# A change to a kernel

A Trainium2 kernel in raw Bass. Each change is traced through the code before it is run; then its result is given, and at the end why.

## The inputs

The reference program's inputs, by name, type and shape:

~~~text
x: float32 [8192, 128]
adj: int32 [8192, 8192]
L0_gnn_W: float32 [128, 128]
L0_gnn_a: float32 [256, 1]
L1_gnn_W: float32 [128, 128]
L1_gnn_a: float32 [64, 1]
L1_gnn_gamma: float32 [128]
L1_gnn_beta: float32 [128]
L2_gnn_W: float32 [128, 128]
L2_gnn_b: float32 [128]
L3_gnn_W_w: float32 [128, 128]
L3_gnn_W_b: float32 [128]
L3_gnn_a: float32 [256, 1]
~~~

## The kernel

This version passes the check below. Parts that the changes do not touch are left out, as marked.

~~~python
import concourse.bass as bass
from concourse import mybir
from contextlib import ExitStack
from math import exp
F32 = mybir.dt.float32
F16 = mybir.dt.float16
F8 = mybir.dt.float8e5
I32 = mybir.dt.int32
U8 = mybir.dt.uint8
U16 = mybir.dt.uint16
ALU = mybir.AluOpType
ACT = mybir.ActivationFunctionType
AX = mybir.AxisListType
RMAX = bass.bass_isa.ReduceOp.max
P = 128
BW = 2048
BANK = 512
SLOTS = 4
QR = 4
CAP = 80.0
EPS = 1e-5
CODE_SCALE = 40.0
CODE_BIAS = 0.4054651 - CODE_SCALE
BIT_GT0 = 5
BIT_EQ1 = 1
BIT_2_M7 = 13
MR = 2
PLACES = {
    "attention": {"project_1": 0, "project_2": 3, "project_3": 6, "residual_1": 4, "residual_2": 7,
                  "residual_3": 10, "mean_rows_a": 12, "mean_rows_b": 14, "means_0": 16, "deviations_0a": 17,
                  "deviations_0b": 19, "scales_0": 22, "normalize_0a": 23, "normalize_0b": 25, "store": 27,
                  "finish_0": 28, "split": 30},
    "mask": {"project_1": 0, "project_2": 2, "project_3": 4, "residual_1": 4, "residual_2": 6,
             "residual_3": 8, "mean_rows_a": 9, "mean_rows_b": 9, "means_0": 10, "deviations_0a": 11,
             "deviations_0b": 11, "scales_0": 13, "normalize_0a": 14, "normalize_0b": 14, "own_norm": 16,
             "means_1": 17, "deviations_1a": 17, "deviations_1b": 17, "scales_1": 20, "normalize_1a": 21,
             "normalize_1b": 21, "put": 15, "s2": 16, "turn": 14, "turned": 17, "s1_rows": 18, "s1_stored": 19,
             "finish_0": 17, "finish_1": 23, "split": 23},
    "tail": {"put": 0, "turn": 0, "turned": 4, "s1_rows": 4, "s1_stored": 8, "finish_0": 6},
    "mean_0": {"mean": 17, "mean_copied": 22},
# ... lines 41 to 43 left out
PLACES_OF_TURN = {"attention": QR * SLOTS, "mask": QR * SLOTS // 2}
GT = 3
EB = 3
PROJECTIONS = 3
SPLIT = 4096.0
def graph_layers(nc, x, x_t, adj, w0, w0_t, a0, w1, gamma, beta, w2_t, b2, w3, w3_t, a3, b3, out):
    N, D = x.shape
    NT = N // P
    NB = N // BW
    BT = BW // P
    NQ = NT // SLOTS
    TURNS = NQ // QR
    BK = BW // BANK
    NG = -(-BT // GT)
    with ExitStack() as ctx:
        def sb(name, shape, dt):
            return ctx.enter_context(nc.sbuf_tensor(name, shape, dt))
        def sem(name):
            return ctx.enter_context(nc.semaphore(name))
        code_dram = nc.dram_tensor("code_dram", [NB * NT, P, BW], U8, kind="Internal").ap()
        code_quads = code_dram.rearrange("(n s) p w -> n p s w", s=SLOTS)
        x_in = sb("x_in", [P, NT, D], F32)
# ... lines 66 to 70 left out
        prob = sb("prob", [P, SLOTS, BW], F32)
# ... lines 72 to 83 left out
        sq3 = sq[:, :].rearrange("p (t d) -> p t d", d=D)
        x_t_sb = [prob[:, 3, :], res[:, :, :].rearrange("p t d -> p (t d)"), sq[:, :], sums_t[:, :]]
# ... lines 86 to 88 left out
        ones = sb("ones", [P, P], F32)
        s2_row = sb("s2_row", [P, D], F32)
        eps_c = sb("eps_c", [P, 1], F32)
        minus_1 = sb("minus_1", [P, 1], F32)
# ... lines 93 to 96 left out
        w_tr = [prob[:, 2, n * D:(n + 1) * D] for n in range(2)]
        gamma_b = sb("gamma_b", [P, D], F32)
        beta_b = sb("beta_b", [P, D], F32)
        a_cols = sb("a_cols", [P, 4], F32)
        b3_col = sb("b3_col", [P, 1], F32)
        b2_row = sb("b2_row", [1, D], F32)
        b3_wide = prob[:, 2, 2 * D:3 * D]
        a2_wide = prob[:, 2, 3 * D:4 * D]
        b3_b = sb("b3_b", [P, D], F32)
        sv0 = sb("sv0", [P, 2], F32)
        c3 = sb("c3", [P, 1], F32)
        s_nat = sb("s_nat", [P, NT, 2], F32)
        x_part = sb("x_part", [P, NB, D], F32)
        mean_b = sb("mean_b", [P, D], F32)
# ... lines 111 to 114 left out
        v_nat = sb("v_nat", [P, NT], F32)
        v_mean = sb("v_mean", [P, NT], F32)
        den = sb("den", [P, 4, BT], F32)
        s2_rel = den[:, :, :].rearrange("p a t -> p (a t)")
        stat = sb("stat", [P, 5, BT], F32)
        acc = ctx.enter_context(nc.psum_tensor("acc", [P, BK, BANK], F32))
        epi = [ctx.enter_context(nc.psum_tensor(f"epi{n}", [P, BANK], F32)) for n in range(EB)]
        small = ctx.enter_context(nc.psum_tensor("small", [P, BANK], F32))
        banks = [e[:, :] for e in epi] + [small[:, :]]
        SNAT = small[:, 16:16 + 2 * BT].rearrange("p (t c) -> p t c", c=2)
        MEAN = small[:, 128:256]
        COL = small[:, 256:257]
        weights_in = sem("weights_in")
        x_loaded = sem("x_loaded")
        x_t_in = [sem(f"x_t_in{n}") for n in range(4)]
        consts_ready = sem("consts_ready")
        fold_ready = sem("fold_ready")
        fold_products = sem("fold_products")
        s1_wide_ready = sem("s1_wide_ready")
        weights_ready = sem("weights_ready")
        h_ready = sem("h_ready")
        h_used = sem("h_used")
        s0_ready = sem("s0_ready")
        s0_used = sem("s0_used")
# ... lines 139 to 145 left out
        def of(layer, name):
            key = f"l{layer}_{name}"
            if key not in named:
                named[key] = sem(key)
            return named[key]
        LAYERS = (0, 1, 2, 3)
        ATTENTION = {0: 0.01, 3: 0.2}
        MEAN_ROWS = (0, 1, 3)
        LAYER_NORMS = {0: 1, 1: 2, 2: 1, 3: 1}
        def is_at(index, n):
            return isinstance(index, int) and index == n
        def kind(layer):
            return "attention" if layer in ATTENTION else "mask"
        def nothing():
            pass
        NOTHING = [nothing] * (QR * SLOTS)
        def at_places(layer, items):
            per_turn = PLACES_OF_TURN[kind(layer)]
            late = [[] for _ in range(max([place for place, _ in items] + [0]) // per_turn * per_turn + per_turn)]
            for place, piece in items:
                late[place].append(piece)
            return [(lambda those=those: [piece() for piece in those]) for those in late]
        def items(where, pieces):
            return [(PLACES[where][name], piece) for name, piece in pieces.items() if name in PLACES[where]]
        def placed(layer, pieces):
            return at_places(layer, items(kind(layer), pieces))
        def run(pieces, but=()):
            for name, piece in pieces.items():
                if name not in but:
                    piece()
        def blocks(eng, layer, quad, first_late, pieces, peel_last=False):
            per_turn = PLACES_OF_TURN[kind(layer)]
            per_quad = per_turn // QR
            def turn_of(ib, turn, late):
                for c in range(QR):
                    quad(ib, turn, c, late[c * per_quad:(c + 1) * per_quad])
# ... lines 182 to 199 left out
        def _(sp):
            for dst, src in ((w_raw[:, 0, :], w0), (w_tr[0], w0_t), (w_raw[:, 1, :], w1), (w_raw[:, 2, :], w2_t),
                             (w_raw[:, 3, :], w3), (w_tr[1], w3_t), (a_cols[:, 0:2], a0), (a_cols[:, 2:4], a3),
                             (b3_col[:, :], b3.rearrange("(d a) -> d a", a=1)),
                             (b2_row[:, :], b2.rearrange("(a d) -> a d", a=1)),
                             (b3_b[:, :], b3.partition_broadcast(P)),
                             (gamma_b[:, :], gamma.partition_broadcast(P)),
                             (beta_b[:, :], beta.partition_broadcast(P))):
                sp.dma_start(dst, src).then_inc(weights_in, 16)
            for n in range(NB):
                sp.dma_start(x_t_sb[n], x_t[:, n * BW:(n + 1) * BW]).then_inc(x_t_in[n], 16)
            sp.dma_start(x_in[:, :, :], x.rearrange("(t p) d -> p t d", p=P)).then_inc(x_loaded, 16)
            for k in range(SLOTS):
                sp.dma_start(adj_sb[:, k, :], adj[k]).then_inc(adj_in[k], 16)
            with sp.Fori(1, NB * NQ) as q:
                for k in range(SLOTS):
                    sp.wait_ge(of(0, "prob_ready"), (q - 1) * SLOTS + (k + 1))
                    sp.wait_ge(adj_coded, (q - 1) * SLOTS + (k + 1))
                    sp.dma_start(adj_sb[:, k, :], adj[q * SLOTS + k]).then_inc(adj_in[k], 16)
            for layer in (1, 2, 3):
                for c in range(QR):
                    if layer == 1:
                        sp.wait_ge(of(0, "prob_ready"), NB * NT - SLOTS + (c + 1))
                        sp.wait_ge(adj_coded, NB * NT - SLOTS + (c + 1))
                        if c == 0:
                            for k in range(SLOTS):
                                sp.wait_ge(code_stored[k], 16 * NB * NQ)
                    else:
                        sp.wait_ge(of(layer - 1, "mask_ready"), NB * NQ - QR + (c + 1))
                    sp.dma_start(quad_u8[:, c, :, :], code_quads[c]).then_inc(of(layer, f"code_in{c}"), 16)
                if layer == 1:
                    for k in range(SLOTS):
                        sp.wait_ge(code_stored[k], 16 * NB * NQ + 16)
                with sp.Fori(1, NB * TURNS) as turn:
                    for c in range(QR):
                        if layer in ATTENTION:
                            sp.wait_ge(of(layer, "prob_ready"), (turn - 1) * (QR * SLOTS) + (c + 1) * SLOTS)
                        else:
                            sp.wait_ge(of(layer, "mask_ready"), (turn - 1) * QR + (c + 1))
                        sp.dma_start(quad_u8[:, c, :, :], code_quads[turn * QR + c])\
                            .then_inc(of(layer, f"code_in{c}"), 16)
        @block.gpsimd
        def _(pool):
            nc.gpsimd.memset(ones[:, :], 1.0).then_inc(consts_ready, 1)
            nc.gpsimd.memset(eps_c[:, :], EPS).then_inc(consts_ready, 1)
            nc.gpsimd.memset(minus_1[:, :], -1.0).then_inc(consts_ready, 1)
            nc.gpsimd.memset(code_bias[:, :], CODE_BIAS).then_inc(consts_ready, 1)
            nc.gpsimd.memset(ident[:, :], 0.0).then_inc(consts_ready, 1)
            pool.wait_ge(consts_ready, 5)
            nc.gpsimd.affine_select(out=ident[:, :], in_=ident[:, :], compare_op=ALU.not_equal, fill=1.0, base=0,
                                    pattern=[[-1, P]], channel_multiplier=1).then_inc(consts_ready, 1)
            for layer in ATTENTION:
                pool.wait_ge(of(layer, "smax_ready"), 1)
                nc.gpsimd.partition_all_reduce(s_max[:, 1:2], s_max[:, 0:1], P, RMAX).then_inc(of(layer, "s_all"), 1)
        @block.scalar
        def _(act):
            def exps(layer):
                al = ATTENTION[layer]
                act.wait_ge(of(layer, "logs_ready"), 1)
                nc.scalar.activation(r_nat[:, :], s2_rel, ACT.Exp, scale=1.0 - al)\
                    .then_inc(of(layer, "exps_ready"), 1)
                nc.scalar.activation(v_nat[:, :], s2_rel, ACT.Exp, scale=al)\
                    .then_inc(of(layer, "exps_ready"), 1)
            def first_rows(g):
                act.wait_ge(of(0, "row_ready"), g + 1)
                src = acc[:, g, :] if g < BK else small[:, :]
                nc.scalar.activation(w_row[:, g * BANK:(g + 1) * BANK], src, ACT.Exp, scale=1.0 - ATTENTION[0],
                                     bias=w_bias[:, 0:1]).then_inc(of(0, "row_exps"), 1)
            def last_rows(ib):
                act.wait_ge(of(3, "s1_copied"), (ib + 2) * BK)
                nc.scalar.activation(w_row[:, ib * BW:(ib + 1) * BW], w_row[:, ib * BW:(ib + 1) * BW], ACT.Exp,
                                     scale=1.0 - ATTENTION[3], bias=w_bias[:, 0:1]).then_inc(of(3, "row_exps"), BK)
            def stationary(layer, j, k, count):
                act.wait_ge(of(layer, "prob_used"), count)
                src = x_in if layer == 0 else x_cur
                nc.scalar.activation(xs[:, k, 1:D], src[:, j, 1:D], ACT.Identity, scale=v_nat[:, j],
                                     bias=v_mean[:, j]).then_inc(of(layer, "xs_ready"), 1)
                nc.scalar.copy(xs[:, k, 0:1], v_nat[:, j]).then_inc(of(layer, "xs_ready"), 1)
            def take_sums(layer, ib):
                if layer in ATTENTION:
                    act.wait_ge(of(layer, "prob_used"), ib * NT + (NT + SLOTS))
                else:
                    act.wait_ge(quad_used, ((layer - 1) * NB + ib) * NQ + (NQ + MR))
                for b in range(BK):
                    nc.scalar.copy(sums_t[:, b * BANK:(b + 1) * BANK], acc[:, b, :])\
                        .then_inc(of(layer, "sums_ready"), 1)
            def pieces(layer, ib):
                norms = LAYER_NORMS[layer]
                def deviations(n, tiles):
                    act.wait_ge(of(layer, "means_ready"), ib * norms + (n + 1))
                    for t in tiles:
                        ins = nc.scalar.activation(sq3[:, t, :], res[:, t, :], ACT.Square, bias=stat[:, 0, t:t + 1],
                                                   accum_out=stat[:, 1, t:t + 1])
                    if tiles[-1] < BT - 1:
                        return
                    ins.then_inc(of(layer, "squared"), 1)
                    act.wait_ge(of(layer, "squared"), ib * norms + (n + 1))
                    nc.scalar.activation(stat[:, 2, :], stat[:, 1, :], ACT.Sqrt, scale=1.0 / D, bias=eps_c[:, 0:1])\
                        .then_inc(of(layer, "std_ready"), 1)
                def normalize(n, tiles):
                    act.wait_ge(of(layer, "scales_ready"), ib * norms + (n + 1))
                    to_x = layer == 0 or (layer == 1 and n == 1)
                    for t in tiles:
                        to = x_cur[:, bass.ds(ib * BT + t, 1), :].rearrange("p a d -> p (a d)") if to_x else res[:, t, :]
                        ins = nc.scalar.activation(to, res[:, t, :], ACT.Identity, scale=stat[:, 3, t:t + 1],
                                                   bias=stat[:, 4, t:t + 1])
                    if tiles[-1] == BT - 1:
                        ins.then_inc(of(layer, "x_stored" if to_x else "normed"), 1)
                def put_result():
                    act.wait_ge(of(layer, "normed"), ib + 1)
                    nc.scalar.copy(x_cur[:, bass.ds(ib * BT, BT), :], res[:, :, :]).then_inc(of(layer, "x_stored"), 1)
                def store():
                    act.wait_ge(of(layer, "normed"), ib + 1)
                    act.dma_start(out.rearrange("(b t p) d -> b p t d", p=P, t=BT)[ib], res[:, :, :])\
                        .then_inc(out_stored, 16)
                def turned():
                    act.wait_ge(of(2, "s2_summed"), ib + 1)
                    for g in range(BK):
                        act.wait_ge(of(layer, "tr_ready"), ib * BK + (g + 1))
                        nc.scalar.copy(sq[:, g * BANK:(g + 1) * BANK], banks[g])\
                            .then_inc(of(layer, "tr_copied"), 1)
                def s1_stored():
                    for g in range(BK):
                        act.wait_ge(of(3, "s1_ready"), ib * BK + (g + 1))
                        nc.scalar.copy(w_row[:, bass.ds(ib * BW + g * BANK, BANK)], banks[g])\
                            .then_inc(of(3, "s1_copied"), 1)
                def split():
                    act.wait_ge(of(layer, "x_stored"), ib + 2)
                    nc.scalar.activation(parts[layer + 1][:, bass.ds(ib, 1), 0, :, 1:D].rearrange("p b t d -> p (b t) d"),
                                         x_cur[:, bass.ds(ib * BT, BT), 1:D],
                                         ACT.Copy, scale=SPLIT).then_inc(of(layer + 1, "hi_ready"), 1)
                upper, lower = range(BT // 2), range(BT // 2, BT)
                late = {}
                for n in range(norms):
                    late[f"deviations_{n}a"] = lambda n=n: deviations(n, upper)
                    late[f"deviations_{n}b"] = lambda n=n: deviations(n, lower)
                    late[f"normalize_{n}a"] = lambda n=n: normalize(n, upper)
                    late[f"normalize_{n}b"] = lambda n=n: normalize(n, lower)
                if layer == 2:
                    late.update(put=put_result, turned=turned, s1_stored=s1_stored)
                else:
                    late.update({"store": store} if layer == 3 else {"split": split})
                return late
            def attention_quad(layer, ib, turn, c, late):
                q = turn * QR + c
                for k in range(SLOTS):
                    step = ib * NT + q * SLOTS + k
                    j = bass.ds(q * SLOTS + k, 1)
                    if layer == 0:
                        act.wait_ge(adj_in[k], (ib * NQ + q) * 16 + 16)
                        act.wait_ge(code_stored[k], (ib * NQ + q) * 16 + 16)
                    stationary(layer, j, k, step + 1)
# ... lines 352 to 368 left out
            def mask_quad(layer, ib, turn, c, late):
                if c == 0 and is_at(turn, 0) and not is_at(ib, 0):
                    take_sums(layer, ib - 1)
                late[0]()
                late[1]()
# ... lines 374 to 401 left out
        def _(dve):
            count = [0]
            def link(ins):
                count[0] += 1
                ins.then_inc(dve_chain, 1)
                dve.wait_ge(dve_chain, count[0])
            def prepare_weights():
                dve.wait_ge(consts_ready, 6)
                nc.vector.tensor_copy(fold_t[:, :], ident[:, :]).then_inc(fold_ready, 1)
                nc.vector.tensor_copy(proj[0][:, 0:D], ident[:, :]).then_inc(fold_ready, 1)
                dve.wait_ge(fold_ready, 2)
                nc.vector.memset(fold_t[0:1, :], -1.0).then_inc(fold_ready, 1)
                nc.vector.memset(proj[0][:, 0:1], -1.0).then_inc(fold_ready, 1)
                dve.wait_ge(fold_ready, 4)
                nc.vector.memset(fold_t[0:1, 0:1], 0.0).then_inc(fold_ready, 1)
                nc.vector.memset(proj[0][0:1, 0:1], 0.0).then_inc(fold_ready, 1)
                for n in range(4):
                    link(nc.vector.tensor_copy(proj[n][:, D:D + 1], ident[:, 0:1]))
                dve.wait_ge(weights_in, 16 * 13)
                nc.vector.tensor_scalar(b3_wide, ones[:, :], b3_col[:, 0:1], None, ALU.mult).then_inc(fold_ready, 1)
                nc.vector.tensor_scalar(a2_wide, ones[:, :], a_cols[:, 3:4], None, ALU.mult).then_inc(fold_ready, 1)
                dve.wait_ge(fold_products, 1)
                link(nc.vector.tensor_scalar(proj[1][:, 0:D], epi[0][:, 0:D], 1.0 / SPLIT, None, ALU.mult))
                link(nc.vector.tensor_scalar(proj[2][:, 0:D], epi[0][:, D:2 * D], 1.0 / SPLIT, None, ALU.mult))
                link(nc.vector.tensor_copy(proj[3][:, 0:D], epi[0][:, 2 * D:3 * D]))
                link(nc.vector.tensor_copy(proj[2][0:1, 0:D], b2_row[:, :]))
                link(nc.vector.tensor_copy(proj[3][0:1, 0:D], b3_b[0:1, :]))
                nc.vector.tensor_scalar(s1_wide[0][:, :], ones[:, :], epi[1][:, 0:1], None, ALU.mult)\
                    .then_inc(s1_wide_ready, 1)
                link(nc.vector.memset(sv0[:, 1:2], 1.0 / D))
                link(nc.vector.tensor_copy(sv0[:, 0:1], epi[1][:, 1:2]))
                link(nc.vector.tensor_copy(s2_row[:, :], epi[1][:, D:2 * D]))
                nc.vector.tensor_scalar(s1_wide[3][:, :], ones[:, :], epi[1][:, 2:3], None, ALU.mult)\
                    .then_inc(s1_wide_ready, 1)
                nc.vector.tensor_reduce(c3[:, :], epi[1][:, 4:6], AX.X, ALU.add).then_inc(weights_ready, 1)
            def first_s():
                for ib in range(NB):
                    dve.wait_ge(s0_ready, ib + 1)
                    nc.vector.tensor_copy(s_nat[:, ib * BT:(ib + 1) * BT, :], SNAT).then_inc(s0_used, 1)
            def add_h(n):
                if n == 0:
                    dve.wait_ge(x_loaded, 16)
                dve.wait_ge(h_ready, n + 1)
                nc.vector.tensor_tensor(x_cur[:, 4 * n:4 * n + 4, :], epi[n % EB][:, :].rearrange("p (t d) -> p t d", d=D),
                                        x_in[:, 4 * n:4 * n + 4, :], ALU.add).then_inc(h_used, 1)
            def sum_x(ib):
                nc.vector.tensor_reduce(x_part[:, ib, :], x_in[:, ib * BT:(ib + 1) * BT, :].rearrange("p t d -> p d t"),
                                        AX.X, ALU.add).then_inc(of(0, "sum_ready"), 1)
            def mean_pieces(layer):
                def column_copied():
                    dve.wait_ge(of(layer, "col_ready"), 1)
                    nc.vector.tensor_scalar(t_wide, ones[:, :], COL, 1.0 / N, ALU.mult, ALU.mult)\
                        .then_inc(of(layer, "col_copied"), 1)
                def mean_copied():
                    dve.wait_ge(of(layer, "mean_product"), 1)
                    if layer == 3:
                        ins = nc.vector.tensor_tensor(mean_b[:, :], MEAN, b3_b[:, :], ALU.add)
                    elif layer == 1:
                        ins = nc.vector.tensor_copy(mean_b[:, :], MEAN)
                    else:
                        ins = nc.vector.tensor_scalar(mean_b[:, :], MEAN, 1.0 / N, None, ALU.mult)
                    ins.then_inc(of(layer, "mean_ready"), 1)
                    dve.wait_ge(of(layer, "mean_ready"), 1)
                return {"column_copied": column_copied, "mean_copied": mean_copied} if layer \
                    else {"mean_copied": mean_copied}
            def cap_row(layer, ib):
                dve.wait_ge(of(layer, "row_exps"), (ib + 1) * BK)
                nc.vector.tensor_scalar(w_row[:, ib * BW:(ib + 1) * BW], w_row[:, ib * BW:(ib + 1) * BW], exp(CAP), None,
                                        ALU.min).then_inc(of(layer, "row_capped"), 1)
            def attention_rows(layer):
                al = ATTENTION[layer]
                if layer == 0:
                    dve.wait_ge(s0_used, NB)
                else:
                    dve.wait_ge(of(2, "s2_summed"), NB)
                nc.vector.tensor_reduce(s_max[:, 0:1], s_nat[:, :, 0], AX.X, ALU.max)\
                    .then_inc(of(layer, "smax_ready"), 1)
                if layer == 0:
                    for n in range(BK):
                        add_h(n)
                dve.wait_ge(of(layer, "s_all"), 1)
                if layer == 0:
                    nc.vector.tensor_scalar(w_bias[:, :], s_max[:, 1:2], 1.0 - al, None, ALU.mult)
                else:
                    nc.vector.tensor_scalar(w_bias[:, :], s_max[:, 1:2], c3[:, 0:1], 1.0 - al, ALU.add, ALU.mult)
                nc.vector.tensor_scalar(s2_rel, s_nat[:, :, 0], s_max[:, 1:2], None, ALU.subtract)\
                    .then_inc(of(layer, "logs_ready"), 1)
                dve.wait_ge(of(layer, "exps_ready"), 2)
                if layer == 0:
                    nc.vector.scalar_tensor_tensor(v_mean[:, :], v_nat[:, :], -1.0, s_nat[:, :, 1], ALU.mult,
                                                   ALU.mult).then_inc(of(layer, "bias_ready"), 1)
                else:
                    nc.vector.memset(v_mean[:, :], 0.0).then_inc(of(layer, "bias_ready"), 1)
                cap_row(layer, 0)
            CHAIN = {0: 19, 1: 24, 2: 12, 3: 19}
            def pieces(layer, ib):
                done = [0]
                mean_rows = layer in MEAN_ROWS
                norms = LAYER_NORMS[layer]
                def mark(ins):
                    done[0] += 1
                    ins.then_inc(of(layer, "chain"), 1)
                def tie(ins):
                    mark(ins)
                    dve.wait_ge(of(layer, "chain"), ib * CHAIN[layer] + done[0])
                def residual(groups):
                    t0, t1 = groups[0] * GT, min(groups[-1] * GT + GT, BT)
                    for g in groups:
                        dve.wait_ge(of(layer, "proj_ready"), ib * NG + (g + 1))
                        n = min(GT, BT - g * GT)
                        mark(nc.vector.tensor_copy(
                            den[:, 0, g * GT:g * GT + n],
                            epi[g % EB][:, 0:n * (D + 1)].rearrange("p (k c) -> p k c", c=D + 1)[:, :, D]))
                    dve.wait_ge(of(layer, "chain"), ib * CHAIN[layer] + done[0])
                    full = 0
                    if mean_rows:
                        tie(nc.vector.tensor_scalar(den[:, 1, t0:t1], den[:, 0, t0:t1], 0.0, None, ALU.is_equal))
                        tie(nc.vector.tensor_tensor(den[:, 2, t0:t1], den[:, 0, t0:t1], den[:, 1, t0:t1], ALU.add))
                        full = 2
                    tie(nc.vector.reciprocal(den[:, 3, t0:t1], den[:, full, t0:t1]))
                    if groups[0] == 0:
                        if layer == 3:
                            dve.wait_ge(out_stored, ib * 16 + 16)
                        else:
                            dve.wait_ge(of(layer, "x_stored"), ib + 1)
                    for g in groups:
                        for t in range(g * GT, min(g * GT + GT, BT)):
                            k = t - g * GT
                            src = epi[g % EB][:, k * (D + 1):k * (D + 1) + D]
                            if layer == 1:
                                ins = nc.vector.tensor_scalar(res[:, t, :], src, den[:, 3, t:t + 1], None, ALU.mult)
                            else:
                                ins = nc.vector.scalar_tensor_tensor(
                                    res[:, t, :], src, den[:, 3, t:t + 1],
                                    x_cur[:, bass.ds(ib * BT + t, 1), :].rearrange("p a d -> p (a d)"), ALU.mult, ALU.add)
                        ins.then_inc(of(layer, "proj_read"), 1)
                def take_mean_a():
                    dve.wait_ge(of(layer, "proj_read"), ib * NG + (NG + EB))
                    tie(nc.vector.tensor_tensor(sq3, den[:, 1, :].unsqueeze(2).to_broadcast([P, BT, D]),
                                                mean_b[:, :].unsqueeze(1).to_broadcast([P, BT, D]), ALU.mult))
                def take_mean_b():
                    tie(nc.vector.tensor_tensor(res[:, :, :], res[:, :, :], sq3, ALU.add))
                def means(n):
                    if n == 0:
                        dve.wait_ge(of(layer, "proj_read"), ib * NG + (NG + EB))
                    tie(nc.vector.tensor_reduce(stat[:, 4, :], res[:, :, :], AX.X, ALU.add))
                    nc.vector.tensor_scalar(stat[:, 0, :], stat[:, 4, :], -1.0 / D, None, ALU.mult)\
                        .then_inc(of(layer, "means_ready"), 1)
                def scales(n):
                    dve.wait_ge(of(layer, "std_ready"), ib * norms + (n + 1))
                    tie(nc.vector.reciprocal(stat[:, 3, :], stat[:, 2, :]))
                    nc.vector.tensor_tensor(stat[:, 4, :], stat[:, 3, :], stat[:, 0, :], ALU.mult)\
                        .then_inc(of(layer, "scales_ready"), 1)
                def own_norm():
                    dve.wait_ge(of(layer, "normed"), ib + 1)
                    tie(nc.vector.tensor_tensor(res[:, :, :], res[:, :, :],
                                                gamma_b[:, :].unsqueeze(1).to_broadcast([P, BT, D]), ALU.mult))
                    tie(nc.vector.tensor_tensor(res[:, :, :], res[:, :, :],
                                                beta_b[:, :].unsqueeze(1).to_broadcast([P, BT, D]), ALU.add))
                    tie(nc.vector.tensor_tensor(res[:, :, :], res[:, :, :], x_cur[:, bass.ds(ib * BT, BT), :], ALU.add))
                def next_s2():
                    dve.wait_ge(of(2, "normed"), ib + 1)
                    tie(nc.vector.tensor_tensor(sq3, res[:, :, :], s2_row[:, :].unsqueeze(1).to_broadcast([P, BT, D]),
                                                ALU.mult))
                    nc.vector.tensor_reduce(s_nat[:, bass.ds(ib * BT, BT), 0:1].rearrange("p t a -> p (t a)"), sq3, AX.X,
                                            ALU.add).then_inc(of(2, "s2_summed"), 1)
                def finish():
                    if layer + 1 in MEAN_ROWS:
                        dve.wait_ge(of(layer, "x_stored"), ib + 2)
                        nc.vector.tensor_reduce(x_part[:, bass.ds(ib, 1), :].rearrange("p a d -> p (a d)"),
                                                x_cur[:, bass.ds(ib * BT, BT), :].rearrange("p t d -> p d t"),
                                                AX.X, ALU.add).then_inc(of(layer + 1, "sum_ready"), 1)
                    assert done[0] == CHAIN[layer], (layer, done[0])
                def split():
                    dve.wait_ge(of(layer + 1, "hi_ready"), ib + 1)
                    hi_lo = parts[layer + 1][:, bass.ds(ib, 1), :, :, :].rearrange("p b h t d -> p (b h) t d")
                    for h in range(2):
                        nc.vector.tensor_scalar(hi_lo[:, h, :, 0:1], ones[:, 0:BT].unsqueeze(2), 1.0 - h, None, ALU.mult)
                    nc.vector.scalar_tensor_tensor(hi_lo[:, 1, :, 1:D], x_cur[:, bass.ds(ib * BT, BT), 1:D], SPLIT,
                                                   hi_lo[:, 0, :, 1:D], ALU.mult, ALU.subtract)\
                        .then_inc(of(layer + 1, "lo_ready"), 1)
                late = {f"residual_{n + 1}": lambda n=n: residual(range(n * NG // PROJECTIONS, (n + 1) * NG // PROJECTIONS))
                        for n in range(PROJECTIONS)}
                if mean_rows:
                    late.update(mean_rows_a=take_mean_a, mean_rows_b=take_mean_b)
                late.update(means_0=lambda: means(0), scales_0=lambda: scales(0))
                if norms == 2:
                    late.update(own_norm=own_norm, means_1=lambda: means(1), scales_1=lambda: scales(1))
                if layer == 2:
                    late["s2"] = next_s2
                late[f"finish_{norms - 1}"] = finish
# ... lines 593 to 613 left out
            def codes_in(layer, ib, turn, c):
                dve.wait_ge(of(layer, f"code_in{c}"), (ib * TURNS + turn) * 16 + 16)
# ... lines 616 to 664 left out
                    last_of_2 = pieces(layer, NB - 1)
                    run(last_of_2, but=PLACES["tail"])
        @block.tensor
        def _(pe):
            def prepare_weights():
                pe.wait_ge(weights_in, 16 * 13)
                pe.wait_ge(fold_ready, 8)
                for n in range(3):
                    nc.tensor.matmul(epi[0][:, n * D:(n + 1) * D], fold_t[:, :], w_raw[:, n + 1, :], start=True, stop=True)
                nc.tensor.matmul(epi[1][:, 0:2], w_tr[0], a_cols[:, 0:2], start=True, stop=True)
                nc.tensor.matmul(epi[1][:, 2:4], w_tr[1], a_cols[:, 2:4], start=True, stop=True)
                nc.tensor.matmul(epi[1][:, 4:6], b3_wide, a_cols[:, 2:4], start=True, stop=True)
                nc.tensor.matmul(epi[1][:, D:2 * D], a2_wide, w_tr[1], start=True, stop=True)\
                    .then_inc(fold_products, 1)
                pe.wait_ge(weights_ready, 1)
            def row_product(g):
                pe.wait_ge(s1_wide_ready, 1)
                if g >= BK:
                    pe.wait_ge(s0_used, NB)
                    pe.wait_ge(of(0, "row_exps"), g)
                b = g % BK
                nc.tensor.matmul(acc[:, b, :] if g < BK else small[:, :], s1_wide[0][:, :],
                                 x_t_sb[g // BK][:, b * BANK:(b + 1) * BANK], start=True, stop=True)\
                    .then_inc(of(0, "row_ready"), 1)
            def first_s():
                for ib in range(NB):
                    pe.wait_ge(x_t_in[ib], 16)
                    if ib == 0:
                        for g in range(BK):
                            row_product(g)
                    if ib:
                        pe.wait_ge(s0_used, ib)
                    for t in range(BT):
                        mm = nc.tensor.matmul(SNAT[:, t, :], x_t_sb[ib][:, t * P:(t + 1) * P], sv0[:, :],
                                              start=True, stop=True)
                    mm.then_inc(s0_ready, 1)
            def h_products(n):
                if n >= EB:
                    pe.wait_ge(h_used, n - EB + 1)
                for k in range(4):
                    t = n % BK * 4 + k
                    mm = nc.tensor.matmul(epi[n % EB][:, k * D:(k + 1) * D], x_t_sb[n // BK][:, t * P:(t + 1) * P],
                                          w_raw[:, 0, :], start=True, stop=True)
                mm.then_inc(h_ready, 1)
            def mean_pieces(layer):
                def column():
                    pe.wait_ge(of(layer, "sum_ready"), NB)
                    if layer == 3:
                        pe.wait_ge(of(3, "s1_copied"), NB * BK + BK)
                    for b in range(NB):
                        mm = nc.tensor.matmul(COL, x_part[:, b, :], ones[:, 0:1], start=(b == 0), stop=(b == NB - 1))
                    mm.then_inc(of(layer, "col_ready"), 1)
                def mean():
                    if layer == 0:
                        pe.wait_ge(of(0, "sum_ready"), NB)
                        pe.wait_ge(of(0, "row_exps"), NB * BK)
                        for b in range(NB):
                            mm = nc.tensor.matmul(MEAN, ones[:, :], x_part[:, b, :], start=(b == 0), stop=(b == NB - 1))
                    else:
                        pe.wait_ge(of(layer, "col_copied"), 1)
                        mm = nc.tensor.matmul(MEAN, t_wide, w_raw[:, layer, :], start=True, stop=True)
                    mm.then_inc(of(layer, "mean_product"), 1)
                return {"column": column, "mean": mean} if layer else {"mean": mean}
            def pieces(layer, ib):
                def project(groups):
                    if groups[0] == 0:
                        pe.wait_ge(of(layer, "sums_ready"), ib * BK + 2 * BK)
                        if layer == 2:
                            pe.wait_ge(of(3, "s1_copied"), ib * BK + BK)
                    for g in groups:
                        pe.wait_ge(of(layer, "proj_read"), ib * NG + (g + 1))
                        for t in range(g * GT, min(g * GT + GT, BT)):
                            k = t - g * GT
                            mm = nc.tensor.matmul(epi[g % EB][:, k * (D + 1):(k + 1) * (D + 1)],
                                                  sums_t[:, t * P:(t + 1) * P], proj[layer][:, :], start=True, stop=True)
                        mm.then_inc(of(layer, "proj_ready"), 1)
                def turn():
                    pe.wait_ge(of(layer, "normed"), ib + 1)
                    for g in range(BK):
                        for k in range(4):
                            mm = nc.tensor.transpose(banks[g][:, k * P:(k + 1) * P], res[:, g * 4 + k, :], ident[:, :])
                        mm.then_inc(of(layer, "tr_ready"), 1)
                def s1_rows():
                    pe.wait_ge(of(layer, "tr_copied"), ib * BK + BK)
                    for g in range(BK):
                        nc.tensor.matmul(banks[g], s1_wide[3][:, :], sq[:, g * BANK:(g + 1) * BANK],
                                         start=True, stop=True).then_inc(of(3, "s1_ready"), 1)
                late = {f"project_{n + 1}": lambda n=n: project(range(n * NG // PROJECTIONS, (n + 1) * NG // PROJECTIONS))
                        for n in range(PROJECTIONS)}
                if layer == 2:
                    late.update(turn=turn, s1_rows=s1_rows)
                return late
# ... lines 757 to 799 left out
                pe.sem_inc(of(layer, "proj_read"), EB)
# ... lines 801 to 816 left out
_LAYOUT = {
# ... lines 818 to 828 left out
def kernel(**inputs):
# ... lines 830 to 836 left out
    for name, lay in _LAYOUT.items():
        a = _np.ascontiguousarray(lay(inputs))
        arrays[f"in_{name}"] = a
        args.append(nc.dram_tensor(f"in_{name}", a.shape, _mybir.dt.from_np(a.dtype), kind="ExternalInput").ap())
    out = nc.dram_tensor("out_0", inputs["x"].shape, _mybir.dt.float32, kind="ExternalOutput").ap()
# ... lines 842 to 845 left out
~~~

## The check

Each version is built for the chip and then run in the instruction-level simulator with its race detector on. The run must end, and the outputs must be finite and agree with the reference within bounds. A version can fail by a data race, a semaphore race, a deadlock, NaN or inf, wrong values, a read of memory that it has not written, or a refusal by the build. The simulator fills memory that was never written with NaN and refuses most reads of bytes that still belong to an earlier tile. The race detector takes semaphore waits and drains, with what follows from them, as order. Queue order serves between TensorE's matmuls and transposes, except in the row-tile case below; on another engine it does not order a compute instruction's write after an earlier compute instruction's read, whatever the distance. It also counts as data races, when nothing orders them, two engines on one PSUM bank and 32-partition quadrant, reads included; two matmuls from different row tiles of one tiling mode into one bank and quadrant; and two Pool instructions in which different Q7 cores both read or both write the same 16 partitions, the cores being counted from each operand's start partition. A wait on an engine's compute instruction covers its earlier compute instructions. Most reads of SBUF or PSUM bytes last written under another tensor's name are refused, padding included.

## Change 1, to the kernel above

~~~diff
--- before.py
+++ after.py
@@ -27,11 +27,11 @@
 MR = 2
 PLACES = {
     "attention": {"project_1": 0, "project_2": 3, "project_3": 6, "residual_1": 4, "residual_2": 7,
-                  "residual_3": 10, "mean_rows_a": 12, "mean_rows_b": 14, "means_0": 16, "deviations_0a": 17,
+                  "residual_3": 10, "spread_mean": 12, "take_mean": 14, "means_0": 16, "deviations_0a": 17,
                   "deviations_0b": 19, "scales_0": 22, "normalize_0a": 23, "normalize_0b": 25, "store": 27,
                   "finish_0": 28, "split": 30},
     "mask": {"project_1": 0, "project_2": 2, "project_3": 4, "residual_1": 4, "residual_2": 6,
-             "residual_3": 8, "mean_rows_a": 9, "mean_rows_b": 9, "means_0": 10, "deviations_0a": 11,
+             "residual_3": 8, "spread_mean": 8, "take_mean": 9, "means_0": 10, "deviations_0a": 11,
              "deviations_0b": 11, "scales_0": 13, "normalize_0a": 14, "normalize_0b": 14, "own_norm": 16,
              "means_1": 17, "deviations_1a": 17, "deviations_1b": 17, "scales_1": 20, "normalize_1a": 21,
              "normalize_1b": 21, "put": 15, "s2": 16, "turn": 14, "turned": 17, "s1_rows": 18, "s1_stored": 19,
@@ -101,7 +101,9 @@
         b3_col = sb("b3_col", [P, 1], F32)
         b2_row = sb("b2_row", [1, D], F32)
         b3_wide = prob[:, 2, 2 * D:3 * D]
-        a2_wide = prob[:, 2, 3 * D:4 * D]
+        a2_wide = [prob[:, 2, n * D:(n + 1) * D] for n in (3, 4)]
+        s2_row0 = prob[:, 2, 5 * D:6 * D]
+        x_s2 = prob[:, 0:2, :].rearrange("p s (t d) -> p (s t) d", d=D)
         b3_b = sb("b3_b", [P, D], F32)
         sv0 = sb("sv0", [P, 2], F32)
         c3 = sb("c3", [P, 1], F32)
@@ -121,11 +123,11 @@
         epi = [ctx.enter_context(nc.psum_tensor(f"epi{n}", [P, BANK], F32)) for n in range(EB)]
         small = ctx.enter_context(nc.psum_tensor("small", [P, BANK], F32))
         banks = [e[:, :] for e in epi] + [small[:, :]]
-        SNAT = small[:, 16:16 + 2 * BT].rearrange("p (t c) -> p t c", c=2)
+        SNAT = small[:, 0:NT].rearrange("p (t c) -> p t c", c=2)
         MEAN = small[:, 128:256]
         COL = small[:, 256:257]
         weights_in = sem("weights_in")
-        x_loaded = sem("x_loaded")
+        x_loaded = [sem(f"x_loaded{half}") for half in range(2)]
         x_t_in = [sem(f"x_t_in{n}") for n in range(4)]
         consts_ready = sem("consts_ready")
         fold_ready = sem("fold_ready")
@@ -206,11 +208,20 @@
                              (gamma_b[:, :], gamma.partition_broadcast(P)),
                              (beta_b[:, :], beta.partition_broadcast(P))):
                 sp.dma_start(dst, src).then_inc(weights_in, 16)
-            for n in range(NB):
+            def load_x_t(n):
                 sp.dma_start(x_t_sb[n], x_t[:, n * BW:(n + 1) * BW]).then_inc(x_t_in[n], 16)
-            sp.dma_start(x_in[:, :, :], x.rearrange("(t p) d -> p t d", p=P)).then_inc(x_loaded, 16)
+            def load_x(half):
+                tiles = slice(half * NT // 2, (half + 1) * NT // 2)
+                sp.dma_start(x_in[:, tiles, :], x.rearrange("(t p) d -> p t d", p=P)[:, tiles, :])\
+                    .then_inc(x_loaded[half], 16)
+            load_x_t(0)
+            load_x(1)
+            load_x_t(1)
+            load_x(0)
             for k in range(SLOTS):
                 sp.dma_start(adj_sb[:, k, :], adj[k]).then_inc(adj_in[k], 16)
+            for n in range(2, NB):
+                load_x_t(n)
             with sp.Fori(1, NB * NQ) as q:
                 for k in range(SLOTS):
                     sp.wait_ge(of(0, "prob_ready"), (q - 1) * SLOTS + (k + 1))
@@ -255,6 +266,9 @@
         def _(act):
             def exps(layer):
                 al = ATTENTION[layer]
+                if layer:
+                    nc.scalar.activation(v_nat[:, 0:1], minus_1[:, 0:1], ACT.Exp).then_inc(of(3, "table_in"), 1)
+                    act.wait_ge(of(3, "table_in"), 1)
                 act.wait_ge(of(layer, "logs_ready"), 1)
                 nc.scalar.activation(r_nat[:, :], s2_rel, ACT.Exp, scale=1.0 - al)\
                     .then_inc(of(layer, "exps_ready"), 1)
@@ -328,8 +342,13 @@
                     nc.scalar.activation(parts[layer + 1][:, bass.ds(ib, 1), 0, :, 1:D].rearrange("p b t d -> p (b t) d"),
                                          x_cur[:, bass.ds(ib * BT, BT), 1:D],
                                          ACT.Copy, scale=SPLIT).then_inc(of(layer + 1, "hi_ready"), 1)
+                def spread_mean():
+                    act.wait_ge(of(layer, "proj_read"), ib * NG + (NG + EB))
+                    for t in range(BT):
+                        ins = nc.scalar.activation(sq3[:, t, :], mean_b[:, :], ACT.Copy, scale=den[:, 1, t:t + 1])
+                    ins.then_inc(of(layer, "mean_spread"), 1)
                 upper, lower = range(BT // 2), range(BT // 2, BT)
-                late = {}
+                late = {"spread_mean": spread_mean} if layer in MEAN_ROWS else {}
                 for n in range(norms):
                     late[f"deviations_{n}a"] = lambda n=n: deviations(n, upper)
                     late[f"deviations_{n}b"] = lambda n=n: deviations(n, lower)
@@ -419,7 +438,9 @@
                     link(nc.vector.tensor_copy(proj[n][:, D:D + 1], ident[:, 0:1]))
                 dve.wait_ge(weights_in, 16 * 13)
                 nc.vector.tensor_scalar(b3_wide, ones[:, :], b3_col[:, 0:1], None, ALU.mult).then_inc(fold_ready, 1)
-                nc.vector.tensor_scalar(a2_wide, ones[:, :], a_cols[:, 3:4], None, ALU.mult).then_inc(fold_ready, 1)
+                for n in range(2):
+                    nc.vector.tensor_scalar(a2_wide[n], ones[:, :], a_cols[:, 2 * n + 1:2 * n + 2], None, ALU.mult)\
+                        .then_inc(fold_ready, 1)
                 dve.wait_ge(fold_products, 1)
                 link(nc.vector.tensor_scalar(proj[1][:, 0:D], epi[0][:, 0:D], 1.0 / SPLIT, None, ALU.mult))
                 link(nc.vector.tensor_scalar(proj[2][:, 0:D], epi[0][:, D:2 * D], 1.0 / SPLIT, None, ALU.mult))
@@ -431,16 +452,24 @@
                 link(nc.vector.memset(sv0[:, 1:2], 1.0 / D))
                 link(nc.vector.tensor_copy(sv0[:, 0:1], epi[1][:, 1:2]))
                 link(nc.vector.tensor_copy(s2_row[:, :], epi[1][:, D:2 * D]))
+                link(nc.vector.tensor_copy(s2_row0, epi[1][:, 2 * D:3 * D]))
                 nc.vector.tensor_scalar(s1_wide[3][:, :], ones[:, :], epi[1][:, 2:3], None, ALU.mult)\
                     .then_inc(s1_wide_ready, 1)
                 nc.vector.tensor_reduce(c3[:, :], epi[1][:, 4:6], AX.X, ALU.add).then_inc(weights_ready, 1)
             def first_s():
-                for ib in range(NB):
-                    dve.wait_ge(s0_ready, ib + 1)
-                    nc.vector.tensor_copy(s_nat[:, ib * BT:(ib + 1) * BT, :], SNAT).then_inc(s0_used, 1)
+                half = NT // 2
+                dve.wait_ge(x_loaded[1], 16)
+                link(nc.vector.tensor_tensor(x_s2, x_in[:, half:, :], s2_row0.unsqueeze(1).to_broadcast([P, half, D]),
+                                             ALU.mult))
+                nc.vector.tensor_reduce(s_nat[:, half:, 0:1].rearrange("p t a -> p (t a)"), x_s2, AX.X, ALU.add)
+                link(nc.vector.tensor_reduce(s_nat[:, half:, 1:2].rearrange("p t a -> p (t a)"), x_in[:, half:, :], AX.X,
+                                             ALU.add))
+                link(nc.vector.tensor_scalar(s_nat[:, half:, 1:2], s_nat[:, half:, 1:2], 1.0 / D, None, ALU.mult))
+                dve.wait_ge(s0_ready, 1)
+                nc.vector.tensor_copy(s_nat[:, 0:half, :], SNAT).then_inc(s0_used, 1)
             def add_h(n):
                 if n == 0:
-                    dve.wait_ge(x_loaded, 16)
+                    dve.wait_ge(x_loaded[0], 16)
                 dve.wait_ge(h_ready, n + 1)
                 nc.vector.tensor_tensor(x_cur[:, 4 * n:4 * n + 4, :], epi[n % EB][:, :].rearrange("p (t d) -> p t d", d=D),
                                         x_in[:, 4 * n:4 * n + 4, :], ALU.add).then_inc(h_used, 1)
@@ -471,7 +500,7 @@
             def attention_rows(layer):
                 al = ATTENTION[layer]
                 if layer == 0:
-                    dve.wait_ge(s0_used, NB)
+                    dve.wait_ge(s0_used, 1)
                 else:
                     dve.wait_ge(of(2, "s2_summed"), NB)
                 nc.vector.tensor_reduce(s_max[:, 0:1], s_nat[:, :, 0], AX.X, ALU.max)\
@@ -493,7 +522,7 @@
                 else:
                     nc.vector.memset(v_mean[:, :], 0.0).then_inc(of(layer, "bias_ready"), 1)
                 cap_row(layer, 0)
-            CHAIN = {0: 19, 1: 24, 2: 12, 3: 19}
+            CHAIN = {0: 18, 1: 23, 2: 12, 3: 18}
             def pieces(layer, ib):
                 done = [0]
                 mean_rows = layer in MEAN_ROWS
@@ -535,11 +564,9 @@
                                     res[:, t, :], src, den[:, 3, t:t + 1],
                                     x_cur[:, bass.ds(ib * BT + t, 1), :].rearrange("p a d -> p (a d)"), ALU.mult, ALU.add)
                         ins.then_inc(of(layer, "proj_read"), 1)
-                def take_mean_a():
+                def take_mean():
                     dve.wait_ge(of(layer, "proj_read"), ib * NG + (NG + EB))
-                    tie(nc.vector.tensor_tensor(sq3, den[:, 1, :].unsqueeze(2).to_broadcast([P, BT, D]),
-                                                mean_b[:, :].unsqueeze(1).to_broadcast([P, BT, D]), ALU.mult))
-                def take_mean_b():
+                    dve.wait_ge(of(layer, "mean_spread"), ib + 1)
                     tie(nc.vector.tensor_tensor(res[:, :, :], res[:, :, :], sq3, ALU.add))
                 def means(n):
                     if n == 0:
@@ -583,7 +610,7 @@
                 late = {f"residual_{n + 1}": lambda n=n: residual(range(n * NG // PROJECTIONS, (n + 1) * NG // PROJECTIONS))
                         for n in range(PROJECTIONS)}
                 if mean_rows:
-                    late.update(mean_rows_a=take_mean_a, mean_rows_b=take_mean_b)
+                    late["take_mean"] = take_mean
                 late.update(means_0=lambda: means(0), scales_0=lambda: scales(0))
                 if norms == 2:
                     late.update(own_norm=own_norm, means_1=lambda: means(1), scales_1=lambda: scales(1))
@@ -668,39 +695,40 @@
         def _(pe):
             def prepare_weights():
                 pe.wait_ge(weights_in, 16 * 13)
-                pe.wait_ge(fold_ready, 8)
+                pe.wait_ge(fold_ready, 9)
                 for n in range(3):
                     nc.tensor.matmul(epi[0][:, n * D:(n + 1) * D], fold_t[:, :], w_raw[:, n + 1, :], start=True, stop=True)
                 nc.tensor.matmul(epi[1][:, 0:2], w_tr[0], a_cols[:, 0:2], start=True, stop=True)
                 nc.tensor.matmul(epi[1][:, 2:4], w_tr[1], a_cols[:, 2:4], start=True, stop=True)
                 nc.tensor.matmul(epi[1][:, 4:6], b3_wide, a_cols[:, 2:4], start=True, stop=True)
-                nc.tensor.matmul(epi[1][:, D:2 * D], a2_wide, w_tr[1], start=True, stop=True)\
+                nc.tensor.matmul(epi[1][:, 2 * D:3 * D], a2_wide[0], w_tr[0], start=True, stop=True)
+                nc.tensor.matmul(epi[1][:, D:2 * D], a2_wide[1], w_tr[1], start=True, stop=True)\
                     .then_inc(fold_products, 1)
                 pe.wait_ge(weights_ready, 1)
             def row_product(g):
                 pe.wait_ge(s1_wide_ready, 1)
                 if g >= BK:
-                    pe.wait_ge(s0_used, NB)
+                    pe.wait_ge(x_t_in[g // BK], 16)
+                    pe.wait_ge(s0_used, 1)
                     pe.wait_ge(of(0, "row_exps"), g)
                 b = g % BK
                 nc.tensor.matmul(acc[:, b, :] if g < BK else small[:, :], s1_wide[0][:, :],
                                  x_t_sb[g // BK][:, b * BANK:(b + 1) * BANK], start=True, stop=True)\
                     .then_inc(of(0, "row_ready"), 1)
             def first_s():
-                for ib in range(NB):
+                for ib in range(NB // 2):
                     pe.wait_ge(x_t_in[ib], 16)
                     if ib == 0:
                         for g in range(BK):
                             row_product(g)
-                    if ib:
-                        pe.wait_ge(s0_used, ib)
                     for t in range(BT):
-                        mm = nc.tensor.matmul(SNAT[:, t, :], x_t_sb[ib][:, t * P:(t + 1) * P], sv0[:, :],
+                        mm = nc.tensor.matmul(SNAT[:, ib * BT + t, :], x_t_sb[ib][:, t * P:(t + 1) * P], sv0[:, :],
                                               start=True, stop=True)
-                    mm.then_inc(s0_ready, 1)
+                mm.then_inc(s0_ready, 1)
             def h_products(n):
                 if n >= EB:
                     pe.wait_ge(h_used, n - EB + 1)
+                pe.wait_ge(x_t_in[n // BK], 16)
                 for k in range(4):
                     t = n % BK * 4 + k
                     mm = nc.tensor.matmul(epi[n % EB][:, k * D:(k + 1) * D], x_t_sb[n // BK][:, t * P:(t + 1) * P],
~~~

### Trace

1. Hunks in order.
- `PLACES`: `mean_rows_a/b` become `spread_mean` (12 attention, 8 mask) and `take_mean` (14, 9).
- New views of `prob`: `a2_wide[0..1]`, `s2_row0` in slot 2, `x_s2` in slots 0 and 1.
- `SNAT` becomes `small[:, 0:NT]`; `x_loaded` becomes two semaphores.
- SP: `x_t` 0, `x` half 1, `x_t` 1, `x` half 0, `adj`, then `x_t` 2 and 3.
- ACT `exps(3)`: an early Exp into `v_nat[:, 0:1]`, semaphore `table_in`.
- ACT `spread_mean`: writes `sq3`, reads `mean_b`, `den[:, 1]`, increments `mean_spread`.
- DVE weights: two `a2_wide` fills, a copy from `epi[1]` to `s2_row0`.
- DVE `first_s`: upper half of `s_nat` from `x_in`, lower half from `SNAT`; `add_h`, `attention_rows` waits.
- `CHAIN` lowered; `take_mean` waits `mean_spread`.
- PE: `fold_ready` 9, one more matmul, `first_s` over two blocks, `x_t_in` waits.

2. Sizes. `x_t_sb` and `x_t_in` have four entries, which gives NB = 4, N = 8192, NT = 64, BT = 16, BK = 4, NG = 6. Four tiles of D columns fill a 512-column bank, so D = 128. All new buffers are views; no SBUF or PSUM grows. Five semaphores are added (one `x_loaded`, `table_in`, three `mean_spread`); the total cannot be formed from the printed lines.

3. Views. Slot 2 of `prob`: `w_tr` 0:256, `b3_wide` 256:384, `a2_wide` 384:512 and 512:640, `s2_row0` 640:768, all disjoint. `x_s2` is 2 × 2048 = 32 × 128 floats, matching `half` = 32, and the merge `(s t)` is regular since 2048 = 16 × 128. `SNAT` is 64 columns = 32 × 2, below `MEAN` at 128. Whether left-out lines alias further names onto `prob` cannot be read here.

4. `fold_ready`. Do the increments reach 9? Two copies, four memsets, `b3_wide`, two `a2_wide`: 9, all from DVE. PE waits for 9, which covers both fills.

5. `epi[1]`. The new matmul writes columns 256:384 with `start=True, stop=True`. The Trainium skill, "PSUM — Partial Sum Buffer", states that a first matmul clears the bank's bits but not its data; no group in this bank accumulates, so columns 0:6 and 128:256 survive. `fold_products` rides on the last matmul, and matmuls complete in program order. DVE copies to `s2_row0` after `wait_ge(fold_products, 1)` and before the `weights_ready` increment that PE waits on before reusing the bank.

6. Values of the upper `s_nat`. `a2_wide[0][k, m]` = `a_cols[k, 1]`, so `s2_row0[m, n]` = Σk `a_cols[k,1]`·`w0_t[k,n]`. The old `sv0[:, 0]` is `epi[1][:, 1]`, the same sum indexed by partition. Column 0 is therefore x·that vector, as before. Column 1 was x·(1/D); now a row sum scaled by `1.0 / D`. The arithmetic agrees up to rounding.

7. Order inside DVE `first_s`. `s2_row0` was written under `link`. `x_in[:, 32:]` is read after `wait_ge(x_loaded[1], 16)`. The product into `x_s2` is linked before the reduce reads it. That reduce carries no increment; is it left unordered? The next reduce writes column 1, different bytes, and its `link` wait covers earlier DVE instructions. The in-place scale follows that wait and is itself linked. Later writers of `prob` slots 0 to 2 sit in left-out code; on DVE they follow the links, and on ACT anything behind `logs_ready` follows them too.

8. `small` bank. PE writes `SNAT[:, 0..31]` for ib = 0, 1, after `x_t_in[0]`, `x_t_in[1]`, and increments `s0_ready` once on the last matmul. DVE waits 1, copies, `s0_used` = 1. `row_product(4)` waits `s0_used` 1 before writing `small`; g = 15 waits `row_exps` 15. `attention_rows(0)` waits `s0_used` 1 before reducing over all 64 entries of column 0. Every printed wait on these two semaphores was lowered to the new count.

9. Removed waits on `x_t_in[2]`, `x_t_in[3]`. The old loop made them for PE. The remaining printed readers are `row_product` (g = 8 waits index 2, g = 12 index 3) and `h_products` (n = 8 and 12 likewise). SP issues those two loads before its `Fori`, with no wait ahead, so they cannot be blocked. One DMA per semaphore, full count 16.

10. `x_in`. DVE waits half 1 in `first_s`, half 0 in `add_h(0)`, and `add_h(0..3)` precede `logs_ready` and `bias_ready`. ACT passes `logs_ready` in `exps(0)`, so `stationary` reads `x_in` behind both halves. The call order of `sum_x` is left out.

11. `table_in`. The early write to `v_nat[:, 0:1]` precedes `logs_ready`; are older reads covered? ACT's layer 0 reads in `stationary` increment `xs_ready`, and `take_sums(0, 3)` waits `prob_used` 192 + 68, which counts PE's use of the last tile. DVE's read for `v_mean` came before all layer 0 chain work that ACT waits on. The full write follows `wait_ge(table_in, 1)`. `minus_1` was set under `consts_ready`, which DVE waits to 6 at the start. exp(−1) is finite and overwritten.

12. `spread_mean` reads. The wait is `proj_read` ≥ 6·ib + 9: 9 at ib = 0, 15 at ib = 1, 27 at ib = 3. PE seeds 3 and DVE adds 6 per block, the last in `residual_3`, after the tied writes of `den[:, 1]`. The next block's `residual_1` rewrites `den[:, 1]` after `take_mean` has waited `mean_spread` ib + 1. `mean_b`: `mean_copied` ends with DVE waiting `mean_ready`, so later `proj_read` increments carry it; for layer 0 it sits at place 22 of its list. Its places for layers 1 and 3 are left out; the read moved only from place 9 or 12 to behind `residual_3` at 8 or 10. The next layer's write of `mean_b` needs `sum_ready` from `finish`, which follows the last `take_mean`.

13. `spread_mean` writes `sq3`. ACT's earlier `deviations` writes are covered by its `squared` wait. DVE's previous `take_mean` read was tied before later `proj_read` increments. Layer 2's users of `sq` end with `s2_summed` and `s1_ready`, which ACT waits on in `turned` and `s1_stored`. After the spread, `deviations` rewrites `sq3` behind `means_ready`, which follows the tied add. The operand is a Copy with an SBUF `[128,1]` fp32 scale; the Trainium skill, "ScalarE: Activation LUTs", lists per-partition pointer scales as an ACTIVATE operand. 0/1 × mean equals the old product.

14. Deadlock? Attention: PE 6, DVE `residual_3` 10, ACT 12, DVE 14, ascending. Mask: PE 4, DVE 8, ACT 8, DVE 9; `residual_3` waits only on `proj_ready` and its chain, not on ACT's place 8. In a plain `run`, ACT takes `spread_mean` first and DVE runs residuals, `take_mean`, `means`, with no cycle. Both names appear in both place tables. The quad bodies are partly left out.

15. `CHAIN`. Layer 0 and 3: 6 marks + 3 × 3 ties + `take_mean` + `means` + `scales` = 18. Layer 1: 15 + 1 + 2 + 2 + 3 = 23. Layer 2 is untouched. The assertion holds.

16. Weighing. No printed line leads to a fault. The riskiest new access is ACT's read of `den[:, 1]` and `mean_b` with its write of `sq3`, closed by `act.wait_ge(of(layer, "proj_read"), ib * NG + (NG + EB))` and `dve.wait_ge(of(layer, "mean_spread"), ib + 1)`. The remaining risk lies in left-out aliases and placements. The version is expected to pass.

Verdict before the run: it passes the check (chance of passing: 77 in 100).

### Result

The version passed the check.

## Why change 1 passed

A near version failed with a data race:

~~~text
PsumBankConflict: PSUM bank conflict (core 0): DVE READ(small) and the earlier PE WRITE(small) both use PSUM bank 7, partitions 0-31, and nothing orders them: the earlier instruction is PE instruction #44 and engine DVE is only synchronized with PE instructions through #28.
Prior Instruction I-7255 :  PE Matmult out=[dt.float32@small_set+94:[[512, 128], [1, 2]]] in=[dt.float32@sv0_set:[[2, 128], [1, 2]], dt.float32@res_set+1920:[[2048, 128], [1, 128]]] start_tensor_calc=True stop_tensor_calc=True tile_size=(128, 128) tile_position=(0, 0)  update:S[s0_ready]++1
[cut]
~~~

From that version to this one (the hunks that bear on the fault; 3 others are left out):

~~~diff
--- before.py
+++ after.py
@@ -124,5 +124,5 @@
         small = ctx.enter_context(nc.psum_tensor("small", [P, BANK], F32))
         banks = [e[:, :] for e in epi] + [small[:, :]]
-        SNAT = [small[:, (1 + n) * 2 * BT:(2 + n) * 2 * BT].rearrange("p (t c) -> p t c", c=2) for n in range(2)]
+        SNAT = small[:, 0:NT].rearrange("p (t c) -> p t c", c=2)
         MEAN = small[:, 128:256]
         COL = small[:, 256:257]
@@ -465,7 +466,6 @@
                                              ALU.add))
                 link(nc.vector.tensor_scalar(s_nat[:, half:, 1:2], s_nat[:, half:, 1:2], 1.0 / D, None, ALU.mult))
-                for ib in range(NB // 2):
-                    dve.wait_ge(s0_ready, ib + 1)
-                    nc.vector.tensor_copy(s_nat[:, ib * BT:(ib + 1) * BT, :], SNAT[ib]).then_inc(s0_used, 1)
+                dve.wait_ge(s0_ready, 1)
+                nc.vector.tensor_copy(s_nat[:, 0:half, :], SNAT).then_inc(s0_used, 1)
             def add_h(n):
                 if n == 0:
@@ -723,7 +723,7 @@
                             row_product(g)
                     for t in range(BT):
-                        mm = nc.tensor.matmul(SNAT[ib][:, t, :], x_t_sb[ib][:, t * P:(t + 1) * P], sv0[:, :],
+                        mm = nc.tensor.matmul(SNAT[:, ib * BT + t, :], x_t_sb[ib][:, t * P:(t + 1) * P], sv0[:, :],
                                               start=True, stop=True)
-                    mm.then_inc(s0_ready, 1)
+                mm.then_inc(s0_ready, 1)
             def h_products(n):
                 if n >= EB:
~~~

The weak place is PSUM tensor `small`. The kernel before the change kept PE off it with `if ib: pe.wait_ge(s0_used, ib)`, and the change deletes that wait. What replaces it is `mm.then_inc(s0_ready, 1)` moved outside the `ib` loop, with one `dve.wait_ge(s0_ready, 1)` and one copy of `SNAT`: DVE reads only after all 32 matmuls, which complete in program order.

The near version incremented per block and gave each block its own columns, `SNAT[0]` at 32:64 and `SNAT[1]` at 64:96. The message's prior instruction writes `small_set+94` (64 + 2 × 15) from `res_set+1920` (15 × 128 in `x_t_sb[1]`): the last matmul of block 1. Counting 8 weight matmuls, 4 row products and 16 per block gives #28 and #44. The DVE read, ordered only through #28, is therefore the copy of `SNAT[0]`: the copy of `SNAT[1]` waits for the increment on #44.

The rule, from the message: two engines on one bank and quadrant need an order. The Trainium skill, "PSUM — Partial Sum Buffer", agrees: disjoint columns of one bank and quadrant still collide, with an error status and wrong reads. Neither version was shown on a chip (not run).

The trace in hindsight. Step 8 decided it: it saw `s0_ready` raised once, on the last matmul, before DVE's copy. It did not state the bank rule, and its last sentence, that every printed wait was lowered, passes over `pe.wait_ge(s0_used, ib)`, which was deleted; step 16 ranked `spread_mean` above this bank as the main risk. Step 13 skipped `sq` as `x_t_sb[2]`, read by PE before layer 0's first spread. Steps 10, 11, 12 and 14 rested partly on left-out call order, counts and placements; steps 3 and 7 on left-out users of `prob`. The pass settles those doubts, and the semaphore total of step 2, for the build and simulator only.

To carry over. When a change drops the wait that held TensorE back until VectorE had read a PSUM bank, check that the reader's wait covers the last matmul into that bank and quadrant that no other wait holds back until the read; separate columns per block do not make the overlap safe.
